# A change to a kernel

A Trainium2 kernel in raw Bass. Each change is traced through the code before it is run; then its result is given, and at the end why.

## The inputs

The reference program's inputs, by name, type and shape:

~~~text
x: float32 [32, 64, 512]
ctx_4096: float32 [32, 64, 512]
pos_BxS2: int32 [32, 64]
mask_BxSxS2_ik0: int32 [32, 64, 64]
L0_xattn_Wq: float32 [512, 4096]
L0_xattn_Wk: float32 [512, 1024]
L0_xattn_Wv: float32 [512, 1024]
L0_xattn_Wo: float32 [4096, 512]
L0_ffn_kernel: float32 [512, 512]
L0_ffn_bias: float32 [512]
~~~

## The kernel

This version passes the check below.

~~~python
from contextlib import ExitStack
import numpy as np
import concourse.bass as bass
from concourse import mybir
F32 = mybir.dt.float32
F32R = mybir.dt.float32r
BF16 = mybir.dt.bfloat16
FP16 = mybir.dt.float16
I32 = mybir.dt.int32
U32 = mybir.dt.uint32
U8 = mybir.dt.uint8
ALU = mybir.AluOpType
ACT = mybir.ActivationFunctionType
AX = mybir.AxisListType
HALVES = 2
GROUPS = 8
CHUNKS = 2
STEPS = HALVES * GROUPS * CHUNKS
PAIRS = 4 * STEPS
HALF = 8 * GROUPS
RAW = 3
WO_RING = 6
PROJ = 3
SCALE = float(1.0 / np.sqrt(np.float32(128.0)))
FIRST = -4
class Queue:
    def __init__(self, sem):
        self.sem, self.count, self.items = sem, 0, []
    def add(self, made, fn, *waits):
        self.items.append((fn, waits, made))
class Program:
    def __init__(self):
        self.at = {}
        self.prod = {}
    def done_by(self, queue, name):
        queue.count += 1
        assert name not in self.at, name
        self.at[name] = (queue.sem, queue.count)
    def issue(self, queue, eng):
        seen = {}
        for fn, waits, made in queue.items:
            for name in waits:
                if name is None:
                    continue
                sem, value = self.at[name]
                if seen.get(id(sem), 0) < value:
                    eng.wait_ge(sem, value)
                    seen[id(sem)] = value
            ins = fn(eng)
            if made is not None and ins is not None:
                ins.then_inc(queue.sem, 1)
def group_of(step):
    return (step // CHUNKS) % GROUPS
def build(nc, x, ctxT, pos, mask, wq, wk, wv, wo, fkT, fbias, table, eye, out):
    ctx = ExitStack()
    with ctx:
        def sb(name, shape, dt):
            return ctx.enter_context(nc.sbuf_tensor(name, shape, dt))
        def pb(name, shape):
            return ctx.enter_context(nc.psum_tensor(name, shape, F32))
        def sem(name):
            return ctx.enter_context(nc.semaphore(name))
        XH, XL = sb("XH", [128, 4, 1024], F32R), sb("XL", [128, 4, 1024], F32R)
        CH, CL = sb("CH", [128, 4, 1024], F32R), sb("CL", [128, 4, 1024], F32R)
        acc = sb("acc", [128, 8, 512], F32)
        COS, SIN = sb("COS", [128, 1024], F32), sb("SIN", [128, 1024], F32)
        qT = sb("qT", [128, 2, 8, 4, 64], F32)
        kT = sb("kT", [128, 2, 512], F32)
        VH, VL = sb("VH", [128, 8, 256], F32R), sb("VL", [128, 8, 256], F32R)
        QH, QL = sb("QH", [128, 4, 4, 128], F32R), sb("QL", [128, 4, 4, 128], F32R)
        KH, KL = sb("KH", [128, 4, 128], F32R), sb("KL", [128, 4, 128], F32R)
        UH, UL = sb("UH", [128, 4, 256], F32R), sb("UL", [128, 4, 256], F32R)
        OH, OL = sb("OH", [128, WO_RING, 512], F32R), sb("OL", [128, WO_RING, 512], F32R)
        raw = sb("raw", [128, RAW, 512], F32)
        AH, AL = sb("AH", [128, 2, 4, 128], F32R), sb("AL", [128, 2, 4, 128], F32R)
        t2 = sb("t2", [128, 512], F32)
        sm = sb("sm", [128, 2, 256], F32)
        PH, PL = sb("PH", [128, 256], F32R), sb("PL", [128, 256], F32R)
        ident = sb("ident", [128, 128], F32)
        mk = sb("mk", [128, 8, 128], U8)
        W4 = sb("W4", [128, 4, 512], BF16)
        bias = sb("bias", [128, 512], F32)
        FH, FL = sb("FH", [128, 4, 128], FP16), sb("FL", [128, 4, 128], FP16)
        tiny = sb("tiny", [128, 96], F32)
        st6, mv, ve, rs = tiny[:, 0:6], tiny[:, 6:8], tiny[:, 8:9], tiny[:, 9:10]
        mhalf, neg = tiny[:, 10:11], tiny[:, 11:12]
        nmx = [tiny[:, 12:16], tiny[:, 16:20]]
        rsum = [tiny[:, 20:24], tiny[:, 24:28]]
        rinv = [tiny[:, 28:32], tiny[:, 32:36]]
        idx = tiny[:, 36:52]
        amax, pw, gt, sc = tiny[:, 52:68], tiny[:, 68:84], nmx, tiny[:, 80:96]
        proj = pb("proj", [128, PROJ, 512])
        pS = pb("pS", [128, 512])
        pT = pb("pT", [128, 512])
        pV = pb("pV", [128, 2, 512])
        pO = pb("pO", [128, 512])
        P = Program()
        pe, act, dve, pool, sp = (Queue(sem("s_" + n)) for n in ("pe", "act", "dve", "pool", "sp"))
        names = {id(pe): "pe"}
        def add(queue, made, fn, *waits):
            if made is not None:
                P.done_by(queue, made)
            queue.add(made, fn, *waits)
        def dma(queue, name, dst, src, slot_sem, count, *waits):
            P.at[name] = (slot_sem, count)
            P.prod[(id(queue), len(queue.items))] = [name]
            queue.add(None, lambda e: (e.dma_start(dst, src).then_inc(slot_sem, 16), None)[1], *waits)
        s_eye, s_bias, s_pos = sem("s_eye"), sem("s_bias"), sem("s_pos")
        s_acc = [sem(f"s_acc{j}") for j in range(8)]
        s_out = [sem(f"s_out{j}") for j in range(8)]
        s_raw = [sem(f"s_raw{j}") for j in range(RAW)]
        s_cs = [sem(f"s_cs{j}") for j in range(RAW)]
        dma(sp, "POS", idx.bitcast(I32), pos, s_pos, 16)
        dma(sp, "X0", acc[:, 0, :], x[0], s_acc[0], 16)
        dma(sp, "EYE", ident[:, :], eye, s_eye, 16)
        for j in range(1, 4):
            dma(sp, f"X{j}", acc[:, j, :], x[j], s_acc[j], 16)
        add(dve, "MHALF", lambda e: e.memset(mhalf, -0.5))
        add(dve, "NEG", lambda e: e.memset(neg, -1.0e9))
        pf, pn = amax, pw
        add(dve, "IX1", lambda e: e.tensor_copy(pf, idx.bitcast(I32)), "POS")
        add(dve, "IX2", lambda e: e.tensor_scalar(pn, pf, 0.0, 512.0, ALU.is_lt, ALU.mult), "IX1")
        add(dve, "IX3", lambda e: e.tensor_tensor(pf, pf, pn, ALU.add), "IX2")
        add(dve, "IX4", lambda e: e.tensor_scalar(pn, pf, 0.0, 511.0, ALU.max, ALU.min), "IX3")
        add(dve, "IDX", lambda e: e.tensor_copy(idx.bitcast(U32), pn), "IX4")
        ring = {"n": 0, "free": [None] * RAW, "sem": [0] * RAW, "gather": [0] * RAW}
        def take(name, loads, *waits):
            place = ring["n"] % RAW
            ring["n"] += 1
            for i, (dst, src) in enumerate(loads(raw[:, place, :])):
                ring["sem"][place] += 16
                dma(sp, f"{name}.{i}" if i + 1 < len(loads(raw[:, place, :])) else name, dst, src,
                    s_raw[place], ring["sem"][place], ring["free"][place], *waits)
            return place
        def release(place, result):
            ring["free"][place] = result
        banks = {"n": 0, "free": [None] * PROJ}
        def bank():
            b = banks["n"] % PROJ
            banks["n"] += 1
            return b, banks["free"][b]
        def bank_free(b, result):
            banks["free"][b] = result
        t2_free = {"by": None}
        def split(name, hi, lo, src, view, free):
            place = take(name + ".raw", lambda r: [(view(r), src)])
            r = view(raw[:, place, :])
            add(act, name + ".hi", lambda e: e.copy(hi, r), name + ".raw", *free)
            add(pool, name, lambda e: e.tensor_tensor(lo, r, hi.bitcast(F32), ALU.subtract), name + ".hi")
            release(place, name)
        k4 = lambda r: r.rearrange("p (k d) -> p k d", k=4)
        def w_q(G, h):
            g = G % GROUPS
            split(f"WQ{G}.{h}", QH[:, h], QL[:, h], wq[4 * g + h], k4, [f"QP{4 * (2 * G - 1) + h}"] if G else [])
        def w_k(G):
            split(f"WK{G}", KH[:, :, :], KL[:, :, :], wk[G % GROUPS], k4, [f"KP{2 * G - 1}"] if G else [])
        def w_v(G):
            E = G - G % 2
            c = slice(128 * (G % 2), 128 * (G % 2) + 128)
            split(f"WV{G}", UH[:, :, c], UL[:, :, c], wv[G % GROUPS], k4, [f"VP{2 * E - 3}.3"] if E else [])
        def w_o(G, h):
            J = 4 * G + h
            r = J % WO_RING
            free = [f"OP{8 * ((J - WO_RING) // 4) + 7}"] if J >= WO_RING else []
            split(f"WO{G}.{h}", OH[:, r], OL[:, r], wo[4 * (G % GROUPS) + h], lambda v: v, free)
        def c_tile(s, t):
            T = 8 * (s // 16) + 4 * (s % 2) + t
            c = slice(512 * (s % 2) + 128 * t, 512 * (s % 2) + 128 * t + 128)
            free = [f"KP{s - 2}", f"VP{s - 4}.3"] if s >= 16 else []
            split(f"C{s}.{t}", CH[:, :, c], CL[:, :, c], ctxT[T], k4, free)
        def norm(tag, src, factor, *waits):
            add(dve, tag + ".st", lambda e: e.bn_stats(st6, src), *waits)
            add(dve, tag + ".mv", lambda e: e.bn_aggr(mv, st6), tag + ".st")
            add(dve, tag + ".ve", lambda e: e.tensor_scalar(ve, mv[:, 1:2], 1e-5, 1.0 / factor ** 2, ALU.add, ALU.mult),
                tag + ".mv")
            add(pool, tag + ".rs", lambda e: e.tensor_tensor(rs, ve, mhalf, ALU.pow), tag + ".ve", "MHALF")
            add(dve, tag + ".xn", lambda e: e.tensor_scalar(t2[:, :], src, mv[:, 0:1], rs, ALU.subtract, ALU.mult),
                tag + ".rs", t2_free["by"])
        def turn(tag, src, n, made_by):
            b, free = bank()
            def go(e):
                for k in range(n):
                    i = e.transpose(proj[:, b, 128 * k:128 * k + 128], src[:, 128 * k:128 * k + 128], ident[:, :])
                return i
            add(pe, tag, go, made_by, free, "EYE")
            return b, proj[:, b, 0:128 * n].rearrange("p (k t) -> p k t", k=n)
        def x_tile(s, t):
            j = 4 * (s % 2) + t
            T = 8 * (s // 16) + j
            if s < 16:
                src, here = acc[:, j, :], f"X{T}"
            else:
                place = take(f"XR{T}", lambda r: [(r, x[T])])
                src, here = raw[:, place, :], f"XR{T}"
            norm(f"LN{T}", src, 1.0, here)
            if s >= 16:
                release(place, f"LN{T}.xn")
            b, v = turn(f"XT{T}", t2, 4, f"LN{T}.xn")
            t2_free["by"] = f"XT{T}"
            c = slice(128 * j, 128 * j + 128)
            free = [f"QP{4 * (s - 2) + 3}"] if s >= 16 else []
            add(act, f"XH{T}", lambda e: e.copy(XH[:, :, c], v), f"XT{T}", *free)
            add(dve, f"XL{T}", lambda e: e.tensor_tensor(XL[:, :, c], v, XH[:, :, c].bitcast(F32), ALU.subtract),
                f"XH{T}")
            bank_free(b, f"XL{T}")
        def rope_tile(s, t):
            j = 4 * (s % 2) + t
            T = 8 * (s // 16) + j
            place = ring["n"] % RAW
            ring["n"] += 1
            ring["gather"][place] += 16
            P.at[f"CS{T}"] = (s_cs[place], ring["gather"][place])
            P.prod[(id(pool), len(pool.items))] = [f"CS{T}"]
            dst = raw[:, place, 0:256]
            pool.add(None, lambda e: (e.indirect_dma_start(
                out=dst, out_offset=None, in_=table,
                in_offset=bass.IndirectOffsetOnAxis(ap=idx[:, T:T + 1].bitcast(U32), axis=0)
            ).then_inc(s_cs[place], 16), None)[1], ring["free"][place], "IDX")
            b, v = turn(f"CT{T}", raw[:, place, :], 2, f"CS{T}")
            release(place, f"CT{T}")
            c = slice(128 * j, 128 * j + 128)
            free = [f"QR{4 * (s - 2) + 3}.t", f"KR{s - 2}.t"] if s >= 16 else []
            add(act, f"COS{T}", lambda e: e.copy(COS[:, c], v[:, 0, :]), f"CT{T}", *free)
            add(act, f"SIN{T}", lambda e: e.copy(SIN[:, c], v[:, 1, :]), f"CT{T}")
            bank_free(b, f"SIN{T}")
        def mask_pair(half, j):
            m = HALF * half + j
            p = 8 * half + j
            place = take(f"MR{m}", lambda r: [
                (r[64 * i:64 * i + 64, 0:128].rearrange("q (b k) -> q b k", b=2).bitcast(I32),
                 mask[2 * p:2 * p + 2].rearrange("b q k -> q b k")) for i in range(2)])
            free = [f"SM{m - 8}"] if half else []
            add(dve, f"MK{m}", lambda e: e.tensor_scalar(mk[:, j, :], raw[:, place, 0:128].bitcast(I32), 0.0, None,
                                                         ALU.is_equal), f"MR{m}", *free)
            release(place, f"MK{m}")
        def three(e, dst, left, right, first=True, last=True):
            n = len(left)
            for k in range(n):
                (lh, ll), (rh, rl) = left[k], right[k]
                e.matmul(dst, lh, rh, start=first and k == 0, stop=False)
                e.matmul(dst, lh, rl, start=False, stop=False)
                i = e.matmul(dst, ll, rh, start=False, stop=last and k == n - 1)
            return i
        def rotate(tag, b, dst, j0, free):
            c = slice(512 * j0, 512 * j0 + 512)
            src = proj[:, b, :]
            add(dve, tag + ".c", lambda e: e.tensor_tensor(
                dst, src.rearrange("p (a t) -> p a t", t=64), COS[:, c].rearrange("p (a t) -> p a t", t=64), ALU.mult),
                *free)
            add(dve, None, lambda e: e.tensor_tensor(t2[0:64, :], src[64:128], SIN[64:128, c], ALU.mult),
                t2_free["by"])
            add(dve, tag + ".t", lambda e: e.tensor_tensor(t2[64:128, :], src[0:64], SIN[0:64, c], ALU.mult))
            bank_free(b, tag + ".t")
            add(pool, tag, lambda e: e.tensor_tensor(
                dst, dst, t2[:, :].rearrange("p (a t) -> p a t", t=64), ALU.add), tag + ".c", tag + ".t")
            t2_free["by"] = tag
        def tiles(s):
            return [8 * (s // 16) + 4 * (s % 2) + t for t in range(4)]
        def project_q(n):
            s, h = n // 4, n % 4
            G = s // 2
            b, free = bank()
            c = slice(512 * (s % 2), 512 * (s % 2) + 512)
            waits = [f"WQ{G}.{h}", free] + ([f"XL{T}" for T in tiles(s)] if h == 0 and s % 16 < 2 else [])
            add(pe, f"QP{n}", lambda e: three(e, proj[:, b, :], [(QH[:, h, k], QL[:, h, k]) for k in range(4)],
                                              [(XH[:, k, c], XL[:, k, c]) for k in range(4)]), *waits)
            need = [f"QP{n}"] + ([f"QK{4 * (s - 2) + 3}"] if s >= 2 else [])
            need += [f"SIN{T}" for T in tiles(s)] if h == 0 and s % 16 < 2 else []
            rotate(f"QR{n}", b, qT[:, s % 2, :, h, :], s % 2, need)
        def project_k(s):
            G = s // 2
            b, free = bank()
            c = slice(512 * (s % 2), 512 * (s % 2) + 512)
            waits = [f"WK{G}", free] + ([f"C{s}.{t}" for t in range(4)] if s % 16 < 2 else [])
            add(pe, f"KP{s}", lambda e: three(e, proj[:, b, :], [(KH[:, k], KL[:, k]) for k in range(4)],
                                              [(CH[:, k, c], CL[:, k, c]) for k in range(4)]), *waits)
            need = [f"KP{s}"] + ([f"QK{4 * (s - 2) + 3}"] if s >= 2 else [])
            rotate(f"KR{s}", b, kT[:, s % 2, :].rearrange("p (a t) -> p a t", t=64), s % 2, need)
        def project_v(s, t):
            G = s // 2
            b, free = bank()
            j = 4 * (s % 2) + t
            c = slice(128 * j, 128 * j + 128)
            waits = [f"WV{G}", f"WV{G + 1}", f"C{s - s % 16 + s % 2}.{t}", free]
            add(pe, f"VP{s}.{t}", lambda e: three(e, proj[:, b, 0:256], [(CH[:, k, c], CL[:, k, c]) for k in range(4)],
                                                  [(UH[:, k, :], UL[:, k, :]) for k in range(4)]), *waits)
            add(act, f"VH{s}.{t}", lambda e: e.copy(VH[:, j, :], proj[:, b, 0:256]), f"VP{s}.{t}",
                *([f"PV{4 * (s - 2) + t}"] if s >= 2 else []))
            add(dve, f"VL{s}.{t}", lambda e: e.tensor_tensor(VL[:, j, :], proj[:, b, 0:256],
                                                             VH[:, j, :].bitcast(F32), ALU.subtract), f"VH{s}.{t}")
            bank_free(b, f"VL{s}.{t}")
        def scores(m):
            s, p = m // 4, m % 4
            def go(e):
                for hp in range(2):
                    for b in range(2):
                        i = e.matmul(pS[:, 128 * hp + 64 * b:128 * hp + 64 * b + 64],
                                     qT[:, s % 2, 2 * p + b, 2 * hp:2 * hp + 2, :].rearrange("p h t -> p (h t)"),
                                     kT[:, s % 2, 128 * p + 64 * b:128 * p + 64 * b + 64], start=True, stop=True)
                return i
            add(pe, f"QK{m}", go, f"QR{4 * s + 3}", f"KR{s}", f"SC{m - 1}" if m else None)
            v = sm[:, m % 2, :]
            add(act, f"SC{m}", lambda e: e.mul(v, pS[:, 0:256], SCALE), f"QK{m}", f"PT{m - 2}" if m >= 2 else None)
        def soft_max(m):
            v = sm[:, m % 2, :]
            v4 = v.rearrange("p (a k) -> p a k", a=4)
            i = m % 2
            j = m % 8
            add(dve, f"SM{m}", lambda e: e.copy_predicated(
                v.rearrange("p (h k) -> p h k", h=2), mk[:, j:j + 1, :].broadcast_to([128, 2, 128]),
                neg.unsqueeze(2).broadcast_to([128, 2, 128])), f"SC{m}", "NEG", f"MK{m - m % HALF + j}")
            add(dve, f"MX{m}", lambda e: e.tensor_reduce(nmx[i], v4, AX.X, ALU.max, negate=True), f"SM{m}")
            add(dve, f"SU{m}", lambda e: e.tensor_tensor(v4, v4, nmx[i].unsqueeze(2).broadcast_to([128, 4, 64]), ALU.add),
                f"MX{m}")
        def exponent(m):
            v = sm[:, m % 2, :]
            add(act, f"EX{m}", lambda e: e.activation(v, v, ACT.Exp), f"SU{m}")
        def divide(m):
            v4 = sm[:, m % 2, :].rearrange("p (a k) -> p a k", a=4)
            i = m % 2
            add(dve, f"RS{m}", lambda e: e.tensor_reduce(rsum[i], v4, AX.X, ALU.add), f"EX{m}")
            add(dve, f"RI{m}", lambda e: e.reciprocal(rinv[i], rsum[i]), f"RS{m}")
            add(dve, f"PN{m}", lambda e: e.tensor_tensor(v4, v4, rinv[i].unsqueeze(2).broadcast_to([128, 4, 64]),
                                                         ALU.mult), f"RI{m}")
        def turn_p(m):
            def go(e):
                for hp in range(2):
                    i = e.transpose(pT[:, 128 * hp:128 * hp + 128], sm[:, m % 2, 128 * hp:128 * hp + 128], ident[:, :])
                return i
            add(pe, f"PT{m}", go, f"PN{m}", f"PL{m - 1}" if m else None)
        def turned_p(m):
            add(act, f"PH{m}", lambda e: e.copy(PH[:, :], pT[:, 0:256]), f"PT{m}", f"PV{m - 1}" if m else None)
        def turned_pl(m):
            add(dve, f"PL{m}", lambda e: e.tensor_tensor(PL[:, :], pT[:, 0:256], PH[:, :].bitcast(F32), ALU.subtract),
                f"PH{m}")
        def values(m):
            s, p = m // 4, m % 4
            G = s // 2
            j = 4 * (s % 2) + p
            c = slice(128 * (G % 2), 128 * (G % 2) + 128)
            sv = s - 2 * (G % 2)
            def go(e):
                for n, (a, w) in enumerate(((VH, PH), (VH, PL), (VL, PH))):
                    for b in range(2):
                        r = slice(64 * b, 64 * b + 64)
                        i = e.matmul(pV[:, b, 0:256], a[r, j, c], w[r, :], start=n == 0, stop=n == 2)
                return i
            add(pe, f"PV{m}", go, f"PL{m}", f"VL{sv}.{p}", f"AL{m - 1}" if m else None)
        def attended(m):
            d = AH[:, m % 2].rearrange("p h (b t) -> p b h t", b=2)
            v = pV[:, :, 0:256].rearrange("p b (h t) -> p b h t", h=4)
            add(act, f"AH{m}", lambda e: e.copy(d, v), f"PV{m}", f"OP{m - 2}" if m >= 2 else None)
        def attended_l(m):
            d = AH[:, m % 2].rearrange("p h (b t) -> p b h t", b=2).bitcast(F32)
            o = AL[:, m % 2].rearrange("p h (b t) -> p b h t", b=2)
            v = pV[:, :, 0:256].rearrange("p b (h t) -> p b h t", h=4)
            add(dve, f"AL{m}", lambda e: e.tensor_tensor(o, v, d, ALU.subtract), f"AH{m}")
        def project_o(m):
            G = m // 8
            rs_ = [(4 * G + h) % WO_RING for h in range(4)]
            if m % 8 == 0:
                for h in range(4):
                    add(pe, f"OP{m}" if h == 3 else None, lambda e, h=h: three(
                        e, pO[:, :], [(AH[:, m % 2, h], AL[:, m % 2, h])], [(OH[:, rs_[h]], OL[:, rs_[h]])],
                        h == 0, h == 3), f"AL{m}", f"WO{G}.{h}", f"AC{m - 1}" if m else None)
            else:
                add(pe, f"OP{m}", lambda e: three(e, pO[:, :], [(AH[:, m % 2, h], AL[:, m % 2, h]) for h in range(4)],
                                                  [(OH[:, r], OL[:, r]) for r in rs_]), f"AL{m}", f"AC{m - 1}")
        def accumulate(m):
            j = m % 8
            T = 8 * (m // HALF) + j
            first = m % HALF < 8
            add(dve, f"AC{m}", lambda e: e.tensor_tensor(acc[:, j, :], pO[:, :], acc[:, j, :], ALU.add), f"OP{m}",
                (f"X{T}b" if T in (6, 7) else f"X{T}") if first else f"AC{m - 8}", f"LN{T}.xn" if first and T < 8 else None)
        def ffn_norm(m):
            j = m % 8
            norm(f"LF{m}", acc[:, j, :], 1024.0, f"AC{m}")
            b, v = turn(f"FT{m}", t2, 4, f"LF{m}.xn")
            t2_free["by"] = f"FT{m}"
            prev = m - 1 if m % 8 else m - HALF + 7
            add(act, f"FH{m}", lambda e: e.copy(FH[:, :, :], v), f"FT{m}", f"FM{prev}" if prev >= 56 else None)
            add(dve, f"FL{m}", lambda e: e.tensor_tensor(FL[:, :, :], v, FH[:, :, :], ALU.subtract), f"FH{m}")
            bank_free(b, f"FL{m}")
        def ffn(m):
            j = m % 8
            T = 8 * (m // HALF) + j
            b, free = bank()
            def go(e):
                for k in range(4):
                    e.matmul(proj[:, b, :], FH[:, k], W4[:, k], start=k == 0, stop=False)
                    i = e.matmul(proj[:, b, :], FL[:, k], W4[:, k], start=False, stop=k == 3)
                return i
            add(pe, f"FM{m}", go, f"FL{m}", free, *[f"W4.{i}" for i in range(4)])
            add(dve, f"FA{m}", lambda e: e.tensor_tensor(acc[:, j, :], proj[:, b, :], acc[:, j, :], ALU.add), f"FM{m}")
            bank_free(b, f"FA{m}")
            add(dve, f"FB{m}", lambda e: e.tensor_tensor(acc[:, j, :], acc[:, j, :], bias[:, :], ALU.add), f"FA{m}", "BIAS")
            dma(sp, f"OUT{T}", out[T], acc[:, j, :], s_out[j], 16 * (m // HALF + 1), f"FB{m}")
        A, B = acc[:, 6, :], acc[:, 7, :]
        last_quant = {"by": None}
        def quantise(i):
            place = take(f"FK{i}", lambda r: [(r, fkT[i])])
            w = raw[:, place, :]
            w3 = w.rearrange("p (b k) -> p b k", k=32)
            A3 = A.rearrange("p (b k) -> p b k", k=32)
            bc = lambda a: a.unsqueeze(2).broadcast_to([128, 16, 32])
            t = f"Q{i}."
            g16 = tiny[:, 12:28]
            seq = [
                lambda e: e.tensor_reduce(amax, w3, AX.X, ALU.max, apply_absolute_value=True),
                lambda e: e.tensor_scalar(amax, amax, 1e-30, None, ALU.max),
                lambda e: e.tensor_scalar(pw.bitcast(I32)[:, 0:16], amax.bitcast(I32), 0x7F800000, None, ALU.bitwise_and),
                lambda e: e.scalar_tensor_tensor(g16, pw, 1.5, amax, ALU.mult, ALU.is_lt),
                lambda e: e.tensor_scalar(g16, g16, 0.25, 0.25, ALU.mult, ALU.add),
                lambda e: e.tensor_tensor(pw, pw, g16, ALU.mult),
                lambda e: e.tensor_scalar(g16.bitcast(I32), pw.bitcast(I32), -1.0, float(0x7F000000), ALU.mult, ALU.add),
                lambda e: e.tensor_tensor(w3, w3, bc(g16), ALU.mult),
                lambda e: e.tensor_scalar(A.bitcast(I32), w.bitcast(I32), 0x7FFFFFFF, None, ALU.bitwise_and),
                lambda e: e.tensor_scalar(B, A, 5.0, 2.0, ALU.is_gt, ALU.mult),
                lambda e: e.scalar_tensor_tensor(B, A, 3.5, B, ALU.is_gt, ALU.add),
                lambda e: e.scalar_tensor_tensor(B, A, 2.5, B, ALU.is_gt, ALU.add),
                lambda e: e.tensor_scalar(B, B, 2.0, None, ALU.mult),
                lambda e: e.scalar_tensor_tensor(B, A, 1.75, B, ALU.is_gt, ALU.add),
                lambda e: e.scalar_tensor_tensor(B, A, 1.25, B, ALU.is_gt, ALU.add),
                lambda e: e.scalar_tensor_tensor(B, A, 0.75, B, ALU.is_gt, ALU.add),
                lambda e: e.scalar_tensor_tensor(B, A, 0.25, B, ALU.is_gt, ALU.add),
                lambda e: e.tensor_scalar(pw, pw, 0.5 / 1024.0, None, ALU.mult),
                lambda e: e.tensor_tensor(A3, B.rearrange("p (b k) -> p b k", k=32), bc(pw), ALU.mult),
                lambda e: e.scalar_tensor_tensor(B.bitcast(U32), w.bitcast(U32), 0x80000000, A.bitcast(U32),
                                                 ALU.bitwise_and, ALU.bitwise_or),
            ]
            for n, fn in enumerate(seq):
                add(dve, f"{t}{n}", fn, f"{t}{n - 1}" if n else f"FK{i}",
                    *((last_quant["by"], "LN6.xn", "LN7.xn") if n == 0 else ()))
            release(place, f"{t}{len(seq) - 1}")
            b, v = turn(t + "T", B, 4, f"{t}{len(seq) - 1}")
            add(act, f"W4.{i}", lambda e: e.copy(W4[:, :, 128 * i:128 * i + 128], v), t + "T")
            bank_free(b, f"W4.{i}")
            last_quant["by"] = t + "T"
        def load_x(half, j):
            T = 8 * half + j
            again = j in (6, 7)
            waits = [f"OUT{T - 8}"] if half else []
            dma(sp, f"X{T}", acc[:, j, :], x[T], s_acc[j], 16 * (half + 1 + (half and again)), *waits)
        def load_x_again(j):
            dma(sp, f"X{j}b", acc[:, j, :], x[j], s_acc[j], 32, last_quant["by"])
        jobs = {}
        def at(slot, *job):
            jobs.setdefault(max(slot, FIRST), []).append(job)
        for G in range(HALVES * GROUPS):
            for h in range(3):
                at(8 * G - 3 + h, w_q, G, h)
            at(8 * G - 1, w_k, G)
            at(8 * G + 1, w_q, G, 3)
            if G % 2 == 0:
                at(8 * G + 1, w_v, G)
                at(8 * G + 2, w_v, G + 1)
            at(8 * G + 3, w_o, G, 0)
            at(8 * G + 4, w_o, G, 1)
            at(8 * G + 8, w_o, G, 2)
            at(8 * G + 8, w_o, G, 3)
        for half in range(HALVES):
            s = 16 * half
            for t in range(4):
                at(4 * (s - 1) + t if half else (-2, -1, 0, 0)[t], c_tile, s, t)
                at(4 * s + t - (1 if half else 0) + (0 if half else 1), c_tile, s + 1, t)
            for j in range(8):
                at(4 * s + 1 + j if not half else 4 * s - 2 + j, mask_pair, half, j)
        end = PAIRS + 13
        for n in range(FIRST, end):
            m = n - 5
            if 0 <= n - 9 < PAIRS:
                accumulate(n - 9)
            if 0 <= n - 11 < PAIRS and (n - 11) % HALF >= 56:
                ffn(n - 11)
            if 0 <= n - 10 < PAIRS and (n - 10) % HALF >= 56:
                ffn_norm(n - 10)
            early = jobs.get(n, [])
            for job in [q for q in early if q[0] is w_o and q[2] >= 2]:
                job[0](*job[1:])
            if 0 <= n < PAIRS:
                project_q(n)
            if 0 <= m < PAIRS:
                scores(m)
                soft_max(m)
            if 0 <= m - 1 < PAIRS:
                turn_p(m - 1)
                turned_p(m - 1)
            if 0 <= m < PAIRS:
                exponent(m)
                divide(m)
            if 0 <= m - 2 < PAIRS:
                values(m - 2)
            if 0 <= m - 1 < PAIRS:
                turned_pl(m - 1)
            if 0 <= m - 2 < PAIRS:
                attended(m - 2)
                attended_l(m - 2)
            for job in [q for q in early if not (q[0] is w_o and q[2] >= 2)]:
                job[0](*job[1:])
            s = (n + 4) // 4
            if s % 16 < 2 and s < STEPS:
                x_tile(s, (n + 4) % 4)
                rope_tile(s, (n + 4) % 4)
            if 0 <= n < PAIRS and n % 4 == 1:
                project_k(n // 4)
            s, t = (n - 3) // 4, (n - 3) % 4
            if 0 <= s < STEPS and group_of(s) % 2 == 0:
                project_v(s, t)
            if 0 <= n - 8 < PAIRS:
                project_o(n - 8)
            if n == FIRST:
                for j in range(4, 8):
                    load_x(0, j)
                dma(sp, "BIAS", bias[:, :], fbias, s_bias, 16)
            if n in (3, 5, 7, 9):
                quantise((n - 3) // 2)
            if n == 10:
                load_x_again(6)
                load_x_again(7)
            if 62 <= n - 7 < 70:
                load_x(1, n - 7 - 62)
        for T in (8 * (HALVES - 1) + j for j in range(8)):
            sp.add(None, lambda e: None, f"OUT{T}")
        block = ctx.enter_context(nc.Block())
        @block.sync
        def _(eng):
            P.issue(sp, eng)
        @block.tensor
        def _(eng):
            P.issue(pe, eng)
        @block.scalar
        def _(eng):
            P.issue(act, eng)
        @block.vector
        def _(eng):
            P.issue(dve, eng)
        @block.gpsimd
        def _(eng):
            P.issue(pool, eng)
def rope_table():
    inv = (np.float32(1.0) / np.float32(10000.0) ** (np.arange(0, 128, 2, dtype=np.float32) / np.float32(128)))
    f = np.arange(512, dtype=np.float32)[:, None] * inv.astype(np.float32)[None, :]
    c, s = np.cos(f), np.sin(f)
    return np.ascontiguousarray(np.concatenate([c, c, s, -s], axis=1).astype(np.float32))
def kernel(x, ctx_4096, pos_BxS2, mask_BxSxS2_ik0, L0_xattn_Wq, L0_xattn_Wk, L0_xattn_Wv, L0_xattn_Wo,
           L0_ffn_kernel, L0_ffn_bias):
    import concourse.bacc as _bacc
    from concourse.bass_utils import run_bass_kernel_spmd as _run
    nc = _bacc.Bacc("TRN2", target_bir_lowering=False, num_devices=1)
    c = np.ascontiguousarray
    wide = lambda w: c(np.asarray(w).reshape(4, 128, -1, 128).transpose(2, 1, 0, 3))
    arrays = {
        "x": c(np.asarray(x).reshape(16, 128, 512)),
        "ctxT": c(np.asarray(ctx_4096).reshape(16, 128, 4, 128).transpose(0, 3, 2, 1)),
        "pos": c(np.asarray(pos_BxS2).reshape(16, 128).T),
        "mask": c(np.asarray(mask_BxSxS2_ik0)),
        "wq": wide(L0_xattn_Wq),
        "wk": wide(L0_xattn_Wk),
        "wv": wide(L0_xattn_Wv),
        "wo": c(np.asarray(L0_xattn_Wo).reshape(32, 128, 512)),
        "fkT": c(np.asarray(L0_ffn_kernel).T.reshape(4, 128, 512)),
        "fbias": c(np.broadcast_to(np.asarray(L0_ffn_bias)[None, :], (128, 512))),
        "table": rope_table(),
        "eye": np.eye(128, dtype=np.float32),
    }
    aps = [nc.dram_tensor(n, a.shape, mybir.dt.from_np(a.dtype), kind="ExternalInput").ap() for n, a in arrays.items()]
    out = nc.dram_tensor("out", (16, 128, 512), F32, kind="ExternalOutput").ap()
    build(nc, *aps, out)
    r = _run(nc, [arrays], core_ids=[0])
    return np.asarray(r.results[0]["out"]).reshape(32, 64, 512)
~~~

## The check

Each version is built for the chip and then run in the instruction-level simulator with its race detector on. The run must end, and the outputs must be finite and agree with the reference within bounds. A version can fail by a data race, a semaphore race, a deadlock, NaN or inf, wrong values, a read of memory that it has not written, or a refusal by the build. The simulator fills memory that was never written with NaN and refuses most reads of bytes that still belong to an earlier tile.

## Change 1, to the kernel above

~~~diff
--- before.py
+++ after.py
@@ -18,7 +18,7 @@
 STEPS = HALVES * GROUPS * CHUNKS
 PAIRS = 4 * STEPS
 HALF = 8 * GROUPS
-RAW = 3
+RAW = 4
 WO_RING = 6
 PROJ = 3
 SCALE = float(1.0 / np.sqrt(np.float32(128.0)))
@@ -81,14 +81,12 @@
         W4 = sb("W4", [128, 4, 512], BF16)
         bias = sb("bias", [128, 512], F32)
         FH, FL = sb("FH", [128, 4, 128], FP16), sb("FL", [128, 4, 128], FP16)
-        tiny = sb("tiny", [128, 96], F32)
-        st6, mv, ve, rs = tiny[:, 0:6], tiny[:, 6:8], tiny[:, 8:9], tiny[:, 9:10]
+        tiny = sb("tiny", [128, 76], F32)
+        st6, mv0, ve0, rs0 = tiny[:, 0:6], tiny[:, 6:8], tiny[:, 8:9], tiny[:, 9:10]
         mhalf, neg = tiny[:, 10:11], tiny[:, 11:12]
-        nmx = [tiny[:, 12:16], tiny[:, 16:20]]
-        rsum = [tiny[:, 20:24], tiny[:, 24:28]]
-        rinv = [tiny[:, 28:32], tiny[:, 32:36]]
-        idx = tiny[:, 36:52]
-        amax, pw, gt, sc = tiny[:, 52:68], tiny[:, 68:84], nmx, tiny[:, 80:96]
+        nmx, rsum, rinv = tiny[:, 12:16], tiny[:, 16:20], tiny[:, 20:24]
+        idx = tiny[:, 28:44]
+        amax, pw = tiny[:, 44:60], tiny[:, 60:76]
         proj = pb("proj", [128, PROJ, 512])
         pS = pb("pS", [128, 512])
         pT = pb("pT", [128, 512])
@@ -168,14 +166,26 @@
             c = slice(512 * (s % 2) + 128 * t, 512 * (s % 2) + 128 * t + 128)
             free = [f"KP{s - 2}", f"VP{s - 4}.3"] if s >= 16 else []
             split(f"C{s}.{t}", CH[:, :, c], CL[:, :, c], ctxT[T], k4, free)
-        def norm(tag, src, factor, *waits):
+        def hold():
+            place = ring["n"] % RAW
+            ring["n"] += 1
+            return place, ring["free"][place]
+        def place_of(tag):
+            if tag in ("LN0", "LN1", "LN2", "LN3"):
+                T = int(tag[2:])
+                return amax[:, 2 * T:2 * T + 2], amax[:, 8 + T:9 + T], amax[:, 12 + T:13 + T]
+            return mv0, ve0, rs0
+        def statistics(tag, src, factor, *waits):
+            mv, ve, rs = place_of(tag)
             add(dve, tag + ".st", lambda e: e.bn_stats(st6, src), *waits)
             add(dve, tag + ".mv", lambda e: e.bn_aggr(mv, st6), tag + ".st")
             add(dve, tag + ".ve", lambda e: e.tensor_scalar(ve, mv[:, 1:2], 1e-5, 1.0 / factor ** 2, ALU.add, ALU.mult),
                 tag + ".mv")
             add(pool, tag + ".rs", lambda e: e.tensor_tensor(rs, ve, mhalf, ALU.pow), tag + ".ve", "MHALF")
-            add(dve, tag + ".xn", lambda e: e.tensor_scalar(t2[:, :], src, mv[:, 0:1], rs, ALU.subtract, ALU.mult),
-                tag + ".rs", t2_free["by"])
+        def normalise(tag, dst, src, free):
+            mv, ve, rs = place_of(tag)
+            add(dve, tag + ".xn", lambda e: e.tensor_scalar(dst, src, mv[:, 0:1], rs, ALU.subtract, ALU.mult),
+                tag + ".rs", free)
         def turn(tag, src, n, made_by):
             b, free = bank()
             def go(e):
@@ -189,35 +199,48 @@
             T = 8 * (s // 16) + j
             if s < 16:
                 src, here = acc[:, j, :], f"X{T}"
+                place, free = hold()
             else:
-                place = take(f"XR{T}", lambda r: [(r, x[T])])
+                place, free = take(f"XR{T}", lambda r: [(r, x[T])]), None
                 src, here = raw[:, place, :], f"XR{T}"
-            norm(f"LN{T}", src, 1.0, here)
-            if s >= 16:
-                release(place, f"LN{T}.xn")
-            b, v = turn(f"XT{T}", t2, 4, f"LN{T}.xn")
-            t2_free["by"] = f"XT{T}"
+            dst = raw[:, place, :]
+            statistics(f"LN{T}", src, 1.0, here)
+            yield
+            normalise(f"LN{T}", dst, src, free)
+            yield
+            b, v = turn(f"XT{T}", dst, 4, f"LN{T}.xn")
+            release(place, f"XT{T}")
             c = slice(128 * j, 128 * j + 128)
             free = [f"QP{4 * (s - 2) + 3}"] if s >= 16 else []
             add(act, f"XH{T}", lambda e: e.copy(XH[:, :, c], v), f"XT{T}", *free)
             add(dve, f"XL{T}", lambda e: e.tensor_tensor(XL[:, :, c], v, XH[:, :, c].bitcast(F32), ALU.subtract),
                 f"XH{T}")
             bank_free(b, f"XL{T}")
+            yield
+        def gather(T):
+            if T < 8:
+                place, free = T % RAW, None
+                dst = qT[:, 1].rearrange("p a h t -> p (a h t)")[:, 256 * T:256 * T + 256]
+            else:
+                place, free = hold()
+                dst = raw[:, place, 0:256]
+            ring["gather"][T % RAW] += 16
+            s_g = s_cs[T % RAW]
+            P.at[f"CS{T}"] = (s_g, ring["gather"][T % RAW])
+            P.prod[(id(pool), len(pool.items))] = [f"CS{T}"]
+            pool.add(None, lambda e: (e.indirect_dma_start(
+                out=dst, out_offset=None, in_=table,
+                in_offset=bass.IndirectOffsetOnAxis(ap=idx[:, T:T + 1].bitcast(U32), axis=0)
+            ).then_inc(s_g, 16), None)[1], free, "IDX")
+            gathered[T] = place, dst
+            if T >= 8:
+                release(place, f"CT{T}")
+        gathered = {}
         def rope_tile(s, t):
             j = 4 * (s % 2) + t
             T = 8 * (s // 16) + j
-            place = ring["n"] % RAW
-            ring["n"] += 1
-            ring["gather"][place] += 16
-            P.at[f"CS{T}"] = (s_cs[place], ring["gather"][place])
-            P.prod[(id(pool), len(pool.items))] = [f"CS{T}"]
-            dst = raw[:, place, 0:256]
-            pool.add(None, lambda e: (e.indirect_dma_start(
-                out=dst, out_offset=None, in_=table,
-                in_offset=bass.IndirectOffsetOnAxis(ap=idx[:, T:T + 1].bitcast(U32), axis=0)
-            ).then_inc(s_cs[place], 16), None)[1], ring["free"][place], "IDX")
-            b, v = turn(f"CT{T}", raw[:, place, :], 2, f"CS{T}")
-            release(place, f"CT{T}")
+            place, src = gathered[T]
+            b, v = turn(f"CT{T}", src, 2, f"CS{T}")
             c = slice(128 * j, 128 * j + 128)
             free = [f"QR{4 * (s - 2) + 3}.t", f"KR{s - 2}.t"] if s >= 16 else []
             add(act, f"COS{T}", lambda e: e.copy(COS[:, c], v[:, 0, :]), f"CT{T}", *free)
@@ -266,6 +289,7 @@
                                               [(XH[:, k, c], XL[:, k, c]) for k in range(4)]), *waits)
             need = [f"QP{n}"] + ([f"QK{4 * (s - 2) + 3}"] if s >= 2 else [])
             need += [f"SIN{T}" for T in tiles(s)] if h == 0 and s % 16 < 2 else []
+            need += ["CT7"] if s == 1 else []
             rotate(f"QR{n}", b, qT[:, s % 2, :, h, :], s % 2, need)
         def project_k(s):
             G = s // 2
@@ -304,23 +328,21 @@
         def soft_max(m):
             v = sm[:, m % 2, :]
             v4 = v.rearrange("p (a k) -> p a k", a=4)
-            i = m % 2
             j = m % 8
             add(dve, f"SM{m}", lambda e: e.copy_predicated(
                 v.rearrange("p (h k) -> p h k", h=2), mk[:, j:j + 1, :].broadcast_to([128, 2, 128]),
                 neg.unsqueeze(2).broadcast_to([128, 2, 128])), f"SC{m}", "NEG", f"MK{m - m % HALF + j}")
-            add(dve, f"MX{m}", lambda e: e.tensor_reduce(nmx[i], v4, AX.X, ALU.max, negate=True), f"SM{m}")
-            add(dve, f"SU{m}", lambda e: e.tensor_tensor(v4, v4, nmx[i].unsqueeze(2).broadcast_to([128, 4, 64]), ALU.add),
+            add(dve, f"MX{m}", lambda e: e.tensor_reduce(nmx, v4, AX.X, ALU.max, negate=True), f"SM{m}")
+            add(dve, f"SU{m}", lambda e: e.tensor_tensor(v4, v4, nmx.unsqueeze(2).broadcast_to([128, 4, 64]), ALU.add),
                 f"MX{m}")
         def exponent(m):
             v = sm[:, m % 2, :]
             add(act, f"EX{m}", lambda e: e.activation(v, v, ACT.Exp), f"SU{m}")
         def divide(m):
             v4 = sm[:, m % 2, :].rearrange("p (a k) -> p a k", a=4)
-            i = m % 2
-            add(dve, f"RS{m}", lambda e: e.tensor_reduce(rsum[i], v4, AX.X, ALU.add), f"EX{m}")
-            add(dve, f"RI{m}", lambda e: e.reciprocal(rinv[i], rsum[i]), f"RS{m}")
-            add(dve, f"PN{m}", lambda e: e.tensor_tensor(v4, v4, rinv[i].unsqueeze(2).broadcast_to([128, 4, 64]),
+            add(dve, f"RS{m}", lambda e: e.tensor_reduce(rsum, v4, AX.X, ALU.add), f"EX{m}")
+            add(dve, f"RI{m}", lambda e: e.reciprocal(rinv, rsum), f"RS{m}")
+            add(dve, f"PN{m}", lambda e: e.tensor_tensor(v4, v4, rinv.unsqueeze(2).broadcast_to([128, 4, 64]),
                                                          ALU.mult), f"RI{m}")
         def turn_p(m):
             def go(e):
@@ -372,15 +394,21 @@
             first = m % HALF < 8
             add(dve, f"AC{m}", lambda e: e.tensor_tensor(acc[:, j, :], pO[:, :], acc[:, j, :], ALU.add), f"OP{m}",
                 (f"X{T}b" if T in (6, 7) else f"X{T}") if first else f"AC{m - 8}", f"LN{T}.xn" if first and T < 8 else None)
-        def ffn_norm(m):
+        def ffn_tile(m):
             j = m % 8
-            norm(f"LF{m}", acc[:, j, :], 1024.0, f"AC{m}")
-            b, v = turn(f"FT{m}", t2, 4, f"LF{m}.xn")
-            t2_free["by"] = f"FT{m}"
+            place, free = hold()
+            dst = raw[:, place, :]
+            statistics(f"LF{m}", acc[:, j, :], 1024.0, f"AC{m}")
+            yield
+            normalise(f"LF{m}", dst, acc[:, j, :], free)
+            yield
+            b, v = turn(f"FT{m}", dst, 4, f"LF{m}.xn")
+            release(place, f"FT{m}")
             prev = m - 1 if m % 8 else m - HALF + 7
             add(act, f"FH{m}", lambda e: e.copy(FH[:, :, :], v), f"FT{m}", f"FM{prev}" if prev >= 56 else None)
             add(dve, f"FL{m}", lambda e: e.tensor_tensor(FL[:, :, :], v, FH[:, :, :], ALU.subtract), f"FH{m}")
             bank_free(b, f"FL{m}")
+            yield
         def ffn(m):
             j = m % 8
             T = 8 * (m // HALF) + j
@@ -432,7 +460,9 @@
                 add(dve, f"{t}{n}", fn, f"{t}{n - 1}" if n else f"FK{i}",
                     *((last_quant["by"], "LN6.xn", "LN7.xn") if n == 0 else ()))
             release(place, f"{t}{len(seq) - 1}")
-            b, v = turn(t + "T", B, 4, f"{t}{len(seq) - 1}")
+        def quantised(i):
+            t = f"Q{i}."
+            b, v = turn(t + "T", B, 4, f"{t}19")
             add(act, f"W4.{i}", lambda e: e.copy(W4[:, :, 128 * i:128 * i + 128], v), t + "T")
             bank_free(b, f"W4.{i}")
             last_quant["by"] = t + "T"
@@ -447,7 +477,7 @@
         def at(slot, *job):
             jobs.setdefault(max(slot, FIRST), []).append(job)
         for G in range(HALVES * GROUPS):
-            for h in range(3):
+            for h in range(0 if G else 1, 3):
                 at(8 * G - 3 + h, w_q, G, h)
             at(8 * G - 1, w_k, G)
             at(8 * G + 1, w_q, G, 3)
@@ -466,14 +496,31 @@
             for j in range(8):
                 at(4 * s + 1 + j if not half else 4 * s - 2 + j, mask_pair, half, j)
         end = PAIRS + 13
+        first = [x_tile(0, t) for t in range(4)]
+        for t in range(4):
+            gather(t)
+            next(first[t])
+        for t in range(4):
+            next(first[t])
+        for t in range(4):
+            next(first[t])
+            if t == 0:
+                w_q(0, 0)
+        gather(4)
+        for t in range(4):
+            rope_tile(0, t)
         for n in range(FIRST, end):
             m = n - 5
             if 0 <= n - 9 < PAIRS:
                 accumulate(n - 9)
-            if 0 <= n - 11 < PAIRS and (n - 11) % HALF >= 56:
-                ffn(n - 11)
+            staged = []
             if 0 <= n - 10 < PAIRS and (n - 10) % HALF >= 56:
-                ffn_norm(n - 10)
+                staged.append(ffn_tile(n - 10))
+            s = (n + 4) // 4
+            if s % 16 < 2 and 0 < s < STEPS:
+                staged.append(x_tile(s, (n + 4) % 4))
+            if len(staged) == 1:
+                next(staged[0])
             early = jobs.get(n, [])
             for job in [q for q in early if q[0] is w_o and q[2] >= 2]:
                 job[0](*job[1:])
@@ -482,6 +529,10 @@
             if 0 <= m < PAIRS:
                 scores(m)
                 soft_max(m)
+            for i, tile in enumerate(staged):
+                if len(staged) > 1:
+                    next(tile)
+                next(tile)
             if 0 <= m - 1 < PAIRS:
                 turn_p(m - 1)
                 turned_p(m - 1)
@@ -498,14 +549,22 @@
             for job in [q for q in early if not (q[0] is w_o and q[2] >= 2)]:
                 job[0](*job[1:])
             s = (n + 4) // 4
-            if s % 16 < 2 and s < STEPS:
-                x_tile(s, (n + 4) % 4)
+            if s % 16 < 2 and 0 < s < STEPS:
                 rope_tile(s, (n + 4) % 4)
+            s = (n + 5) // 4
+            if s % 16 < 2 and 0 < s < STEPS and 8 * (s // 16) + 4 * (s % 2) + (n + 5) % 4 != 4:
+                gather(8 * (s // 16) + 4 * (s % 2) + (n + 5) % 4)
             if 0 <= n < PAIRS and n % 4 == 1:
                 project_k(n // 4)
             s, t = (n - 3) // 4, (n - 3) % 4
             if 0 <= s < STEPS and group_of(s) % 2 == 0:
                 project_v(s, t)
+            if 0 <= n - 11 < PAIRS and (n - 11) % HALF >= 56:
+                ffn(n - 11)
+            for tile in staged:
+                next(tile)
+            if n in (4, 6, 8, 10):
+                quantised((n - 4) // 2)
             if 0 <= n - 8 < PAIRS:
                 project_o(n - 8)
             if n == FIRST:
~~~

### Trace

1. Hunks in order.
 - `RAW` goes 3→4, so `raw`, `s_raw` and `s_cs` get four entries.
 - `tiny` is repacked to 76 columns, with single `nmx/rsum/rinv`.
 - `hold`, `place_of`, `statistics` and `normalise` replace `norm`.
 - `x_tile` becomes a generator with its normalised tile in `raw`.
 - `gather` is split from `rope_tile`. T<8 lands in `qT[:,1]`, on semaphore `s_cs[T % RAW]`.
 - `project_q` adds `CT7`.
 - Softmax uses the single small buffers.
 - `ffn_norm` becomes generator `ffn_tile`.
 - `quantised` is split off.
 - `w_q(0,0)` moves to a prologue.
 - The main loop is reordered with `staged`.

2. Space. `raw` gains 512·4 = 2048 bytes per partition and `tiny` loses 80. Bytes per partition:
 - XH, XL, CH, CL 65536; acc 16384; COS, SIN 8192; qT 16384; kT 4096.
 - VH, VL 16384; QH, QL 16384; KH, KL 4096; UH, UL 8192; OH, OL 24576.
 - raw 8192; AH, AL 8192; t2 2048; sm 2048; PH, PL 2048; ident 512; mk 1024; W4 4096; bias 2048; FH, FL 2048; tiny 304.
 - The sum is 212784. The usable space is about 208 KiB, so very little remains. It fits, unless alignment adds more; every tensor is a multiple of 16 bytes.

3. `tiny` layout. st6 0–5, mv0 6–7, ve0 8, rs0 9, mhalf 10, neg 11, nmx 12–15, rsum 16–19, rinv 20–23, idx 28–43, amax 44–59, pw 60–75. `g16 = tiny[:, 12:28]` covers nmx, rsum, rinv and the unused 24–27, and stops short of idx. Quantise and softmax both run on DVE. Each softmax result is consumed inside its own `soft_max` or `divide` call, and `quantise` is emitted outside both.

4. Do LN0–LN3 statistics in `amax` destroy live index data? `pf` is amax and is last read by IX4. LN0.mv follows LN0.st, behind the IX chain on DVE, and IDX reads `pn`. Columns 0–7, 8–11 and 12–15 are disjoint. `quantise` writes amax first at n=3, after LN0–3.xn on DVE. The scratch use holds.

5. Prologue ring. Four first `next` calls take places 0,1,2,3 with free None. The third `next` calls release them to XT0..XT3. `w_q(0,0)` takes ring 4 = place 0 after `release(0, XT0)`, so its load waits XT0. That one is ordered.

6. `s_cs` in the prologue. gather(0) sets CS0=(s_cs[0],16), and gather(4) sets CS4=(s_cs[0],32). Does anything order gather(4) after CS0 or CT0? Its waits are `free`=None and IDX. Ahead of it on Pool stand LN0–3.rs and WQ0.0. WQ0.0 waits WQ0.0.hi, which reaches back through the load to XT0. XT0 precedes CT0 on PE and does not wait for CS0. ACT runs WQ0.0.hi before COS0. So CT0's wait for 16 has no edge separating it from gather(4)'s increments. The Trainium skill's DMA page warns that two in-flight DMAs sharing a semaphore let one's early completions fill the other's count. This is a possible semaphore race; in likely timing gather(0) lands long before WQ0.0's load allows gather(4). gather(5) at n=0 stands behind C0.1 on Pool, whose `.hi` is behind SIN3 on ACT, so CT1 is finished by then.

7. `gather` into `qT[:,1]`. The row is 8·4·64 = 2048 floats, and T=7 covers 1792–2047. QR4 overwrites it at s=1, with `need` including CT7, and CT0–6 are earlier on PE. Ordered.

8. Generator holds in the loop: `hold()` runs at the first `next`, while `release(place, f"XT{T}")` runs at the last one, after all jobs. During that gap `ring["free"][place]` still names the previous user. Four intervening ring uses would hand out the same place. Ring counts:
 - After the prologue ring n=5, with WQ0.0 in place 0.
 - n=-2: `w_q(0,1)` place 1, `c_tile(0,0)` place 2.
 - n=-1: `w_q(0,2)` place 3, `w_k(0)` place 0, `c_tile(0,1)` place 1. Counter 10.
 - n=0: X4 holds 10%4=2 (free C0.0); `c_tile(0,2)` 3, `c_tile(0,3)` 0. Counter 13. Two uses intervene, then XT4 is released.

9. n=1. X5 holds 13%4=1, free C0.1. The jobs registered at 1 are `w_q(0,3)` (8G+1), `w_v(0)` (8G+1), `c_tile(1,0)` (t+1=1) and `mask_pair(0,0)` (1+j=1). They take 14→2, 15→3, 16→0 and 17→1. `mask_pair` thus receives place 1 while X5 still holds it. Its DMA waits `ring["free"][1]`, still C0.1, since `release(1, XT5)` comes after the jobs.

10. Could another wait on SP order MR0? SP's earlier waits in this trip are XT4 (for place 2), C0.2 (place 3) and C0.3 (place 0). XT4 and C0.3 belong to n=0. LN5.xn waits LN5.rs and C0.1, and XT5 waits LN5.xn. None is an ancestor of MR0, and LN5.xn waits for no MR0. So MR0 writes `raw[:,1,0:128]` while `normalise` writes `raw[:,1,:]` on DVE and XT5 reads it on PE. No edge exists in either direction. MK0 waits MR0 and follows LN5.xn on DVE, which does not order the DMA against LN5.xn.

11. Neighbouring trips. n=2: hold, then `w_v(1)`, `c_tile(1,1)`, mask: three uses, safe. n=3: `w_o(0,0)`, `c_tile(1,2)`, mask: three; quantise's take comes after the release. The overlap at n=1 is therefore isolated here, and sufficient.

12. Remaining places. `quantised(0)` at n=4 names Q0.19, the last of 20 steps, and `last_quant` is updated before quantise(1) at n=5. `load_x_again` at n=10 follows quantised(3). `ffn` at n-11 follows the previous trip's `ffn_tile`, and FH reuse waits FM. Each staged generator gets three `next` calls against three yields, so no StopIteration arises.

13. Weighing. The collision in place 1 between MR0 and LN5.xn/XT5 has no ordering on any schedule. The shared `s_cs[0]` is met earlier in program order, but its outcome depends on whether same-queue gathers count as unordered. The forecast is a data race on `raw` place 1, with a semaphore race as the nearest rival.

Verdict before the run: it fails with a data race (chance of passing: 4 in 100).

### Result

The version failed with a semaphore race.

~~~text
SemaphoreRace: Pool (I-12859) increments semaphore 128:s_cs0 from 16 to 32 and is not ordered after PE (I-565)'s wait for it >= 16, which can be met by Pool (I-12837) (incremented it to 16) and also by this update: on hardware the wait may pass after either.
~~~

## Trying a fix

Step 6 found this fault: `gather(4)` raises `s_cs0` from 16 to 32, unordered after CT0's wait for 16. A repair makes each reused early gather wait on `CT{T - RAW}`. Steps 8 to 10's late release is mended too, here and in `ffn_tile`, by recording the reader at the hold.

~~~diff
--- before.py
+++ after.py
@@ -205,4 +205,5 @@
                 src, here = raw[:, place, :], f"XR{T}"
             dst = raw[:, place, :]
+            release(place, f"XT{T}")
             statistics(f"LN{T}", src, 1.0, here)
             yield
@@ -210,5 +211,4 @@
             yield
             b, v = turn(f"XT{T}", dst, 4, f"LN{T}.xn")
-            release(place, f"XT{T}")
             c = slice(128 * j, 128 * j + 128)
             free = [f"QP{4 * (s - 2) + 3}"] if s >= 16 else []
@@ -220,5 +220,5 @@
         def gather(T):
             if T < 8:
-                place, free = T % RAW, None
+                place, free = T % RAW, f"CT{T - RAW}" if T >= RAW else None
                 dst = qT[:, 1].rearrange("p a h t -> p (a h t)")[:, 256 * T:256 * T + 256]
             else:
@@ -399,4 +399,5 @@
             place, free = hold()
             dst = raw[:, place, :]
+            release(place, f"FT{m}")
             statistics(f"LF{m}", acc[:, j, :], 1024.0, f"AC{m}")
             yield
@@ -404,5 +405,4 @@
             yield
             b, v = turn(f"FT{m}", dst, 4, f"LF{m}.xn")
-            release(place, f"FT{m}")
             prev = m - 1 if m % 8 else m - HALF + 7
             add(act, f"FH{m}", lambda e: e.copy(FH[:, :, :], v), f"FT{m}", f"FM{prev}" if prev >= 56 else None)
~~~

CT0 to CT3 now precede the second increments of their semaphores. MR0 waits for XT5, and gather(11) for XT10; at n=63 to 66 later loads likewise wait for the turn that reads their place. These are forward waits, so deadlock is the new risk. The bank counts show each awaited transpose needing only DVE, ACT and Pool work queued ahead of the blocked items, so none closes a cycle. Space is unchanged, and a pass is likely. Chance of passing: 85 in 100.

The patched version passed the check.

The run confirms that the two mends together remove the semaphore race and let the simulated run end with correct outputs; it was not run on a chip. No run tested the early releases alone, so the `raw` race of steps 8 to 10 stays a finding by reading. The patch cures the fault. It gives up the freedom of `gather(4)` to start before `CT0` has finished. For T=5 to 7 the new wait gives up nothing: those gathers already stand behind `C0.1` on Pool, whose `.hi` follows `SIN3` on ACT, and so come after `CT1` to `CT3`. The deadlock argument before the run left out that the awaited transposes also need loads on SP and earlier work on PE; these too stand ahead of the blocked items.

## Why change 1 failed

The original `rope_tile` used `s_cs[place]` and waited for `ring["free"][place]`, whose chain of users goes back to the previous gather's `CT`. Where DMAs each add 16 to one semaphore, an increment that a wait does not count must be ordered after that wait or after the increments it counted. On a chip `CT0` could otherwise read an unfinished table tile. If gather 0 has already landed, a late wait does no harm; the path through `WQ0.0` makes that likely, not guaranteed.

The trace in hindsight. Step 6 found the exact pair, then set it aside: "in likely timing gather(0) lands long before". Step 13 made it depend on "whether same-queue gathers count as unordered". The DMA page that it cited already says that a shared queue does not order completions, and timing is no edge.

The race of steps 8 to 10 is real by the printed code, though no run showed it. The patched version lacks it, because `release` now names the consumer as soon as the place is held.

Step 10's "None is an ancestor of MR0" holds for `LN5.xn` and `XT5`, which is what the race needs; `XT4`, `C0.1`, `C0.2` and `C0.3` are waited for on SP before MR0 and are its ancestors.

Step 11's "isolated here" covered only early trips. At n=62 `gather(11)` is the fourth use after XR10's and gets its place. At n=63 five jobs (`w_q(8,2)`, `w_k(8)`, `c_tile(17,0)`, `c_tile(16,3)`, `mask_pair(1,1)`) take places while XR11's is held, so the fourth reuses it with a stale wait. Step 13 ranked the race on `raw` place 1 first, although both faults are missing edges and the semaphore pair comes earlier, in the prologue.

To carry over. When a change moves DMAs off a ring but keeps their semaphores indexed modulo the ring depth, check for each reuse that the next increment is ordered after the earlier wait, or after the increments which that wait counted, and count no likely timing as an edge.
